# A change to a kernel

A Trainium2 kernel in Tile for eight cores. Each change is traced through the code before it is run; then its result is given, and at the end why.

## The inputs

From the reference program:

~~~python
kernel_name = 'mk_xattn_ffn_d1_seqx_r8_8c0a59'
~~~

The reference program's inputs, by name, type and shape, before any split over the cores:

~~~text
x: bfloat16 [32, 64, 128]
ctx_1024: bfloat16 [32, 64, 128]
L0_xattn_Wq: bfloat16 [128, 128]
L0_ffn_gate_W: bfloat16 [128, 8]
L0_ffn_W1: bfloat16 [8, 128, 256]
L0_ffn_b1: bfloat16 [8, 256]
L0_ffn_W2: bfloat16 [8, 256, 128]
L0_ffn_b2: bfloat16 [8, 128]
~~~

## The kernel

This version passes the check below.

~~~python
from concourse import mybir
from concourse.masks import make_identity
BF = mybir.dt.bfloat16
F32 = mybir.dt.float32
AL = mybir.AluOpType
AF = mybir.ActivationFunctionType
AX = mybir.AxisListType
NEG = -1.0e30
def input_shard_spec():
    s = (("core_a", "core_b", "hbm"), None, None)
    return {"x": s, "ctx_1024": s}
def kernel(tc, ins, outs):
    nc = tc.nc
    x, ctx = ins["x"], ins["ctx_1024"]
    out = outs[0]
    with (
        tc.sbuf_pool(name="c", bufs=1) as cp,
        tc.sbuf_pool(name="w", bufs=2) as wp,
        tc.psum_pool(name="ps", bufs=2) as pp,
        tc.psum_pool(name="pa", bufs=1) as pa,
    ):
        X = cp.tile([128, 2, 128], BF, name="X")
        C = cp.tile([128, 2, 128], BF, name="C")
        WQ = cp.tile([128, 128], BF, name="WQ")
        GW = cp.tile([128, 8], BF, name="GW")
        B1 = cp.tile([8, 256], BF, name="B1")
        B2 = cp.tile([8, 128], BF, name="B2")
        W1 = cp.tile([128, 8, 256], BF, name="W1")
        W2 = cp.tile([128, 8, 2, 128], BF, name="W2")
        nc.sync.dma_start(X[:], x[:, :, :].rearrange("(t a) s d -> (a s) t d", t=2))
        nc.scalar.dma_start(C[:], ctx[:, :, :].rearrange("(t a) s d -> (a s) t d", t=2))
        nc.sync.dma_start(WQ[:], ins["L0_xattn_Wq"][:, :])
        nc.scalar.dma_start(GW[:], ins["L0_ffn_gate_W"][:, :])
        nc.sync.dma_start(B1[:], ins["L0_ffn_b1"][:, :])
        nc.scalar.dma_start(B2[:], ins["L0_ffn_b2"][:, :])
        nc.sync.dma_start(W1[:], ins["L0_ffn_W1"][:, :, :].rearrange("e d h -> d e h"))
        nc.scalar.dma_start(
            W2[:], ins["L0_ffn_W2"][:, :, :].rearrange("e (p c) o -> p e c o", c=2)
        )
        ident = cp.tile([128, 128], BF, name="ident")
        make_identity(nc, ident[:])
        identf = cp.tile([128, 128], F32, name="identf")
        make_identity(nc, identf[:])
        mask = cp.tile([128, 128], BF, name="mask")
        nc.gpsimd.memset(mask[:], 0.0)
        nc.gpsimd.affine_select(
            out=mask[:], in_=mask[:], compare_op=AL.is_ge, fill=NEG, base=0,
            pattern=[[-1, 128]], channel_multiplier=1,
        )
        nc.gpsimd.memset(mask[64:128, 0:64], NEG)
        eps = cp.tile([128, 1], F32, name="eps")
        nc.gpsimd.memset(eps[:], 1e-5)
        WQT = cp.tile([128, 128], BF, name="WQT")
        p = pp.tile([128, 128], BF, tag="tr")
        nc.tensor.transpose(p[:], WQ[:], ident[:])
        nc.vector.tensor_copy(WQT[:], p[:])
        B1T = cp.tile([128, 2, 8], F32, name="B1T")
        NB1T = cp.tile([128, 2, 8], F32, name="NB1T")
        for c in range(2):
            p = pp.tile([128, 128], BF, tag="tr")
            nc.tensor.transpose(p[:, 0:8], B1[:].rearrange("e (p c) -> e c p", c=2)[:, c, :], ident[0:8, 0:8])
            nc.vector.tensor_copy(B1T[:, c, :], p[:, 0:8])
        ones8 = cp.tile([8, 128], F32, name="ones8")
        OUT = cp.tile([128, 2, 128], BF, name="OUT")
        ALL = cp.tile([128, 8, 256], BF, name="ALL")
        def layernorm(dst, src):
            st = wp.tile([128, 6], F32, tag="st")
            nc.vector.bn_stats(st[:], src)
            mv = wp.tile([128, 2], F32, tag="mv")
            nc.vector.bn_aggr(mv[:], st[:])
            sd = wp.tile([128, 1], F32, tag="sd")
            nc.scalar.activation(sd[:], mv[:, 1:2], AF.Sqrt, bias=eps[:])
            rs = wp.tile([128, 1], F32, tag="rs")
            nc.vector.reciprocal(rs[:], sd[:])
            nc.vector.tensor_scalar(dst, src, mv[:, 0:1], rs[:], AL.subtract, AL.mult)
        XN2T = cp.tile([128, 256], BF, name="XN2T")
        CWT = cp.tile([8, 256], BF, name="CWT")
        R = cp.tile([128, 2, 128], F32, name="R")
        XN2 = cp.tile([128, 2, 128], BF, name="XN2")
        for t in range(2):
            xn = wp.tile([128, 128], BF, tag="xn")
            layernorm(xn[:], X[:, t, :])
            p = pp.tile([128, 128], BF, tag="tr")
            nc.tensor.transpose(p[:], xn[:], ident[:])
            xnT = wp.tile([128, 128], BF, tag="xnT")
            nc.vector.tensor_copy(xnT[:], p[:])
            p = pp.tile([128, 128], BF, tag="tr")
            nc.tensor.transpose(p[:], C[:, t, :], ident[:])
            cT = wp.tile([128, 128], BF, tag="cT")
            nc.vector.tensor_copy(cT[:], p[:])
            q = pp.tile([128, 128], F32, tag="mm")
            nc.tensor.matmul(q[:], WQT[:], xnT[:], start=True, stop=True)
            qT = wp.tile([128, 128], BF, tag="qT")
            nc.vector.tensor_copy(qT[:], q[:])
            k = pp.tile([128, 128], F32, tag="mm")
            nc.tensor.matmul(k[:], WQT[:], cT[:], start=True, stop=True)
            kT = wp.tile([128, 128], BF, tag="kT")
            nc.vector.tensor_copy(kT[:], k[:])
            v = pp.tile([128, 128], F32, tag="mm")
            nc.tensor.matmul(v[:], cT[:], WQT[:], start=True, stop=True)
            V = wp.tile([128, 128], BF, tag="V")
            nc.vector.tensor_copy(V[:], v[:])
            s = pp.tile([128, 128], F32, tag="mm")
            nc.tensor.matmul(s[:], qT[:], kT[:], start=True, stop=False)
            nc.tensor.matmul(s[:], ident[:], mask[:], start=False, stop=True)
            m = wp.tile([128, 1], F32, tag="m")
            nc.vector.reduce_max(m[:], s[:], axis=AX.X)
            sc = 128.0 ** -0.5
            nm = wp.tile([128, 1], F32, tag="nm")
            nc.vector.tensor_scalar(nm[:], m[:], -sc, None, AL.mult)
            P = wp.tile([128, 128], BF, tag="P")
            Z = wp.tile([128, 1], F32, tag="Z")
            nc.scalar.activation(P[:], s[:], AF.Exp, bias=nm[:], scale=sc, accum_out=Z[:])
            rz = wp.tile([128, 1], F32, tag="rz")
            nc.vector.reciprocal(rz[:], Z[:])
            p = pp.tile([128, 128], BF, tag="tr")
            nc.tensor.transpose(p[:], P[:], ident[:])
            PT = wp.tile([128, 128], BF, tag="PT")
            nc.vector.tensor_copy(PT[:], p[:])
            o = pp.tile([128, 128], F32, tag="mm")
            nc.tensor.matmul(o[:], PT[:], V[:], start=True, stop=True)
            x1 = wp.tile([128, 128], F32, tag="x1")
            nc.vector.scalar_tensor_tensor(x1[:], o[:], rz[:], X[:, t, :], AL.mult, AL.add)
            layernorm(XN2[:, t, :], x1[:])
            nc.vector.tensor_tensor(R[:, t, :], x1[:], XN2[:, t, :], AL.add)
            p = pp.tile([128, 128], BF, tag="tr")
            nc.tensor.transpose(p[:], XN2[:, t, :], ident[:])
            nc.vector.tensor_copy(XN2T[:, t * 128 : (t + 1) * 128], p[:])
            g = pp.tile([128, 128], F32, tag="mm")
            nc.tensor.matmul(g[:, 0:8], XN2T[:, t * 128 : (t + 1) * 128], GW[:], start=True, stop=True)
            top = wp.tile([128, 8], F32, tag="top")
            nc.vector.max(top[:], g[:, 0:8])
            ng = wp.tile([128, 1], F32, tag="ng")
            nc.vector.tensor_scalar(ng[:], top[:, 0:1], -1.0, None, AL.mult)
            E = wp.tile([128, 8], F32, tag="E")
            Ez = wp.tile([128, 1], F32, tag="Ez")
            nc.scalar.activation(E[:], g[:, 0:8], AF.Exp, bias=ng[:], accum_out=Ez[:])
            M = wp.tile([128, 8], F32, tag="M")
            Ms = wp.tile([128, 1], F32, tag="Ms")
            nc.vector.scalar_tensor_tensor(M[:], g[:, 0:8], top[:, 1:2], E[:], AL.is_ge, AL.mult, accum_out=Ms[:])
            den = wp.tile([128, 1], F32, tag="den")
            nc.vector.scalar_tensor_tensor(den[:], Ez[:], 1e-8, Ms[:], AL.mult, AL.add)
            rd = wp.tile([128, 1], F32, tag="rd")
            nc.vector.reciprocal(rd[:], den[:])
            CW = wp.tile([128, 8], BF, tag="CW")
            nc.vector.tensor_scalar(CW[:], M[:], rd[:], None, AL.mult)
            p = pp.tile([128, 128], BF, tag="tr")
            nc.tensor.transpose(p[0:8, :], CW[:], ident[:])
            nc.vector.tensor_copy(CWT[:, t * 128 : (t + 1) * 128], p[0:8, :])
        sel = cp.tile([8, 8, 128], BF, name="sel")
        nc.vector.tensor_copy(sel[:], ident[0:8, 0:8].rearrange("k (e o) -> k e o", o=1).to_broadcast([8, 8, 128]))
        CWB = cp.tile([128, 8, 256], BF, name="CWB")
        o2 = [pa.tile([128, 128], F32, name=f"o2_{t}") for t in range(2)]
        for t in range(2):
            nc.tensor.matmul(o2[t][:], CWT[:, t * 128 : (t + 1) * 128], B2[:], start=True, stop=False)
        for e in range(8):
            b = pp.tile([128, 256], F32, tag="mm")
            nc.tensor.matmul(b[:], sel[:, e, :], CWT[:], start=True, stop=True)
            nc.vector.tensor_copy(CWB[:, e, :], b[:])
            for c in range(2):
                h = pp.tile([128, 256], F32, tag="h")
                nc.tensor.matmul(
                    h[:], W1[:, e, :].rearrange("d (p c) -> d c p", c=2)[:, c, :], XN2T[:], start=True, stop=True
                )
                H = wp.tile([128, 256], BF, tag="H")
                nc.scalar.activation(H[:], h[:], AF.Relu, bias=B1T[:, c, e : e + 1])
                H2 = wp.tile([128, 256], BF, tag="H2")
                nc.vector.tensor_tensor(H2[:], H[:], CWB[:, e, :], AL.mult)
                for t in range(2):
                    nc.tensor.matmul(
                        o2[t][:], H2[:, t * 128 : (t + 1) * 128], W2[:, e, c, :], start=False, stop=(e == 7 and c == 1)
                    )
        for t in range(2):
            nc.vector.tensor_tensor(OUT[:, t, :], o2[t][:], R[:, t, :], AL.add)
        with tc.collective(replica_groups=[list(range(8))], shared_outs=[ALL[:]], sems=1) as cc:
            (recv,) = cc.sems
            inc = cc.remote_dma_broadcast_einops(
                ALL[:], OUT[:].rearrange("p t d -> p (t d)"), remote_sem=recv, repeat="R p f -> S p R f"
            )
            cc.wait_inc(recv, inc, acquire=[ALL[:]])
        nc.sync.dma_start(
            out[:, :, :].rearrange("(r t a) s d -> (a s) (r t) d", r=8, t=2),
            ALL[:].rearrange("p r (t d) -> p (r t) d", t=2),
        )
~~~

## The check

Each version is built for the chip and then run in the instruction-level simulator with its race detector on. The run must end, and the outputs must be finite and agree with the reference within bounds. A version can fail by a data race, a semaphore race, a deadlock, NaN or inf, wrong values, a read of memory that it has not written, or a refusal by the build. The simulator fills memory that was never written with NaN and refuses most reads of bytes that still belong to an earlier tile. Tile gives a tile its slot at its first write; tiles of one tag take their slots in the order in which the code first writes them, while other ready work may be reordered; a deadlock over slots is found when the kernel is built. The race detector takes semaphore waits and drains, with what follows from them, as order. Queue order serves between TensorE's matmuls and transposes, except in the row-tile case below; on another engine it does not order a compute instruction's write after an earlier compute instruction's read, whatever the distance. It also counts as data races, when nothing orders them, two engines on one PSUM bank and 32-partition quadrant, reads included; two matmuls from different row tiles of one tiling mode into one bank and quadrant; and two Pool instructions in which different Q7 cores both read or both write the same 16 partitions, the cores being counted from each operand's start partition. A wait on an engine's compute instruction covers its earlier compute instructions. Most reads of SBUF or PSUM bytes last written under another tensor's name are refused, padding included.

## Change 1, to the kernel above

~~~diff
--- before.py
+++ after.py
@@ -1,11 +1,13 @@
 from concourse import mybir
-from concourse.masks import make_identity
 BF = mybir.dt.bfloat16
 F32 = mybir.dt.float32
 AL = mybir.AluOpType
 AF = mybir.ActivationFunctionType
 AX = mybir.AxisListType
+ET = mybir.EngineType
 NEG = -1.0e30
+N_WARM = 6
+DVE_RELU = {(1, 0), (2, 1), (4, 0), (5, 1), (7, 0)}
 def input_shard_spec():
     s = (("core_a", "core_b", "hbm"), None, None)
     return {"x": s, "ctx_1024": s}
@@ -13,172 +15,253 @@
     nc = tc.nc
     x, ctx = ins["x"], ins["ctx_1024"]
     out = outs[0]
+    pe, act, dve, pool, sp = nc.tensor, nc.scalar, nc.vector, nc.gpsimd, nc.sync
     with (
         tc.sbuf_pool(name="c", bufs=1) as cp,
-        tc.sbuf_pool(name="w", bufs=2) as wp,
-        tc.psum_pool(name="ps", bufs=2) as pp,
-        tc.psum_pool(name="pa", bufs=1) as pa,
+        tc.psum_pool(name="ps", bufs=1) as pp,
+        tc.manual_schedule(engines={ET.PE, ET.Activation, ET.DVE, ET.SP}),
     ):
-        X = cp.tile([128, 2, 128], BF, name="X")
-        C = cp.tile([128, 2, 128], BF, name="C")
-        WQ = cp.tile([128, 128], BF, name="WQ")
-        GW = cp.tile([128, 8], BF, name="GW")
-        B1 = cp.tile([8, 256], BF, name="B1")
-        B2 = cp.tile([8, 128], BF, name="B2")
-        W1 = cp.tile([128, 8, 256], BF, name="W1")
-        W2 = cp.tile([128, 8, 2, 128], BF, name="W2")
-        nc.sync.dma_start(X[:], x[:, :, :].rearrange("(t a) s d -> (a s) t d", t=2))
-        nc.scalar.dma_start(C[:], ctx[:, :, :].rearrange("(t a) s d -> (a s) t d", t=2))
-        nc.sync.dma_start(WQ[:], ins["L0_xattn_Wq"][:, :])
-        nc.scalar.dma_start(GW[:], ins["L0_ffn_gate_W"][:, :])
-        nc.sync.dma_start(B1[:], ins["L0_ffn_b1"][:, :])
-        nc.scalar.dma_start(B2[:], ins["L0_ffn_b2"][:, :])
-        nc.sync.dma_start(W1[:], ins["L0_ffn_W1"][:, :, :].rearrange("e d h -> d e h"))
-        nc.scalar.dma_start(
-            W2[:], ins["L0_ffn_W2"][:, :, :].rearrange("e (p c) o -> p e c o", c=2)
-        )
-        ident = cp.tile([128, 128], BF, name="ident")
-        make_identity(nc, ident[:])
-        identf = cp.tile([128, 128], F32, name="identf")
-        make_identity(nc, identf[:])
-        mask = cp.tile([128, 128], BF, name="mask")
-        nc.gpsimd.memset(mask[:], 0.0)
-        nc.gpsimd.affine_select(
-            out=mask[:], in_=mask[:], compare_op=AL.is_ge, fill=NEG, base=0,
+        def sb(name, shape, dt=BF):
+            return cp.tile(shape, dt, name=name)
+        X = sb("X", [128, 2, 128])
+        C = sb("C", [128, 2, 128])
+        WQ = sb("WQ", [128, 128])
+        GW = sb("GW", [128, 8])
+        B1 = sb("B1", [8, 256])
+        B2 = sb("B2", [1, 8, 128])
+        W1 = sb("W1", [128, 8, 256])
+        W2 = sb("W2", [128, 8, 2, 128])
+        sp.dma_start(C[:], ctx[:, :, :].rearrange("a (i t) d -> (a i) t d", t=2))
+        act.dma_start(WQ[:], ins["L0_xattn_Wq"][:, :])
+        pool.dma_start(X[:], x[:, :, :].rearrange("a (i t) d -> (a i) t d", t=2))
+        sp.dma_start(W1[:], ins["L0_ffn_W1"][:, :, :].rearrange("e d h -> d e h"))
+        sp.dma_start(B1[:], ins["L0_ffn_b1"][:, :])
+        sp.dma_start(GW[:], ins["L0_ffn_gate_W"][:, :])
+        sp.dma_start(B2[:], ins["L0_ffn_b2"][:, :].rearrange("(o e) d -> o e d", o=1))
+        sp.dma_start(W2[:], ins["L0_ffn_W2"][:, :, :].rearrange("e (p c) o -> p e c o", c=2))
+        act.preload_act_table_set("natural_log_exp_and_others")
+        ident = sb("ident", [128, 128])
+        mask = sb("mask", [128, 2, 2, 32])
+        eps = sb("eps", [128, 1], F32)
+        ones = sb("ones", [1, 128])
+        zero = sb("zero", [128, 512])
+        dve.memset(zero[:], 0.0)
+        dve.memset(ones[:], 1.0)
+        dve.memset(eps[:], 1e-5)
+        pool.memset(ident[:], 0.0)
+        pool.affine_select(
+            out=ident[:], in_=ident[:], compare_op=AL.not_equal, fill=1.0, base=0,
             pattern=[[-1, 128]], channel_multiplier=1,
         )
-        nc.gpsimd.memset(mask[64:128, 0:64], NEG)
-        eps = cp.tile([128, 1], F32, name="eps")
-        nc.gpsimd.memset(eps[:], 1e-5)
-        WQT = cp.tile([128, 128], BF, name="WQT")
-        p = pp.tile([128, 128], BF, tag="tr")
-        nc.tensor.transpose(p[:], WQ[:], ident[:])
-        nc.vector.tensor_copy(WQT[:], p[:])
-        B1T = cp.tile([128, 2, 8], F32, name="B1T")
-        NB1T = cp.tile([128, 2, 8], F32, name="NB1T")
+        pool.memset(mask[:], 0.0)
+        for b in range(4):
+            m = mask[32 * b : 32 * b + 32]
+            pool.affine_select(
+                out=m, in_=m, compare_op=AL.is_ge, fill=NEG, base=0,
+                pattern=[[1, 2], [-1, 2], [-2, 32]], channel_multiplier=2,
+            )
+        def ps(tag, bufs, dt=F32):
+            return pp.tile([128, 512 if dt == F32 else 1024], dt, tag=tag, bufs=bufs, name=tag)
+        def h_(dt=F32):
+            return ps("h", 3, dt)
+        def y_(dt=F32):
+            return ps("y", 4, dt)
+        warm = ps("o", 1)
+        for _ in range(N_WARM):
+            pe.matmul(warm[:], zero[:, 0:128], zero[:], start=True, stop=True)
+        cTp = h_(BF)
+        for t in range(2):
+            pe.transpose(cTp[:, t * 128 : t * 128 + 128], C[:, t, :], ident[:])
+        Mp = y_()
+        pe.matmul(Mp[:, 0:128], WQ[:], WQ[:], start=True, stop=True)
+        WTp = y_(BF)
+        pe.transpose(WTp[:, 0:128], WQ[:], ident[:])
+        M = sb("M", [128, 128])
+        act.activation(M[:], Mp[:, 0:128], AF.Copy, scale=128.0**-0.5)
+        cT = sb("cT", [128, 4, 2, 32])
+        dve.tensor_copy(cT[:].rearrange("d b u i -> d u b i"), cTp[:, 0:256].rearrange("d (u b i) -> d u b i", u=2, b=4))
+        WQT = sb("WQT", [128, 128])
+        act.copy(WQT[:], WTp[:, 0:128])
+        st = sb("st", [128, 2, 6], F32)
+        mv = sb("mv", [128, 2, 2], F32)
+        lv = sb("lv", [128, 2], F32)
+        rs = sb("rs", [128, 2], F32)
+        XN = sb("XN", [128, 2, 128])
+        for t in range(2):
+            dve.bn_stats(st[:, t, :], X[:, t, :])
+        for t in range(2):
+            dve.bn_aggr(mv[:, t, :], st[:, t, :])
+        act.activation(lv[:], mv[:, :, 1], AF.Ln, bias=eps[:])
+        act.activation(rs[:], lv[:], AF.Exp, scale=-0.5)
+        Gp = h_()
+        pe.matmul(Gp[:, 0:256], M[:], cT[:].rearrange("d b u i -> d (b u i)"), start=True, stop=True)
+        Vp = y_()
+        for b in range(4):
+            pe.matmul(Vp[0:64, 128 * b : 128 * b + 128], cT[:, b].rearrange("d u i -> d (u i)"), WQT[:], start=True, stop=True)
+        G = sb("G", [128, 256])
+        dve.tensor_copy(G[:], Gp[:, 0:256])
+        for t in range(2):
+            dve.tensor_scalar(XN[:, t, :], X[:, t, :], mv[:, t, 0:1], rs[:, t : t + 1], AL.subtract, AL.mult)
+        xTp = h_(BF)
+        for t in range(2):
+            pe.transpose(xTp[:, t * 128 : t * 128 + 128], XN[:, t, :], ident[:])
+        xT = sb("xT", [128, 2, 128])
+        dve.tensor_copy(xT[:], xTp[:, 0:256])
+        V = sb("V", [64, 4, 129])
+        dve.memset(V[:, :, 128:129], 1.0)
+        act.copy(V[:, :, 0:128], Vp[0:64, :].rearrange("k (b d) -> k b d", b=4))
+        Sp = y_()
+        pe.matmul(Sp[:, 0:128], ident[:], mask[:].rearrange("p t u i -> p (t u i)"), start=True, stop=False, skip_group_check=True)
+        for t in range(2):
+            for b in range(4):
+                pe.matmul(
+                    Sp[32 * b : 32 * b + 32, 64 * t : 64 * t + 64], xT[:, t, 32 * b : 32 * b + 32], G[:, 64 * b : 64 * b + 64],
+                    start=False, stop=True, skip_group_check=True,
+                )
+        nm = sb("nm", [128, 2], F32)
+        dve.tensor_reduce(nm[:], Sp[:, 0:128].rearrange("p (t k) -> p t k", t=2), axis=AX.X, op=AL.max, negate=True)
+        P = sb("P", [128, 2, 64])
+        for t in range(2):
+            act.activation(P[:, t, :], Sp[:, 64 * t : 64 * t + 64], AF.Exp, bias=nm[:, t : t + 1])
+        PTp = h_(BF)
+        for t in range(2):
+            pe.transpose(PTp[0:64, t * 128 : t * 128 + 128], P[:, t, :], ident[:])
+        PT = sb("PT", [64, 2, 128])
+        dve.tensor_copy(PT[:], PTp[0:64, 0:256])
+        Op = y_()
+        for t in range(2):
+            for b in range(4):
+                pe.matmul(
+                    Op[32 * b : 32 * b + 32, 129 * t : 129 * t + 129], PT[:, t, 32 * b : 32 * b + 32], V[:, b, :],
+                    start=True, stop=True,
+                )
+        Ov = Op[:, 0:258].rearrange("p (t k) -> p t k", t=2)
+        rz = sb("rz", [128, 2], F32)
+        dve.reciprocal(rz[:], Ov[:, :, 128])
+        x1 = sb("x1", [128, 2, 128], F32)
+        st2 = sb("st2", [128, 2, 6], F32)
+        mv2 = sb("mv2", [128, 2, 2], F32)
+        lv2 = sb("lv2", [128, 2], F32)
+        rs2 = sb("rs2", [128, 2], F32)
+        XN2 = sb("XN2", [128, 2, 128])
+        for t in range(2):
+            dve.scalar_tensor_tensor(x1[:, t, :], Ov[:, t, 0:128], rz[:, t : t + 1], X[:, t, :], AL.mult, AL.add)
+        for t in range(2):
+            dve.bn_stats(st2[:, t, :], x1[:, t, :])
+        for t in range(2):
+            dve.bn_aggr(mv2[:, t, :], st2[:, t, :])
+        act.activation(lv2[:], mv2[:, :, 1], AF.Ln, bias=eps[:])
+        act.activation(rs2[:], lv2[:], AF.Exp, scale=-0.5)
+        for t in range(2):
+            dve.tensor_scalar(XN2[:, t, :], x1[:, t, :], mv2[:, t, 0:1], rs2[:, t : t + 1], AL.subtract, AL.mult)
+        B1p = h_(BF)
         for c in range(2):
-            p = pp.tile([128, 128], BF, tag="tr")
-            nc.tensor.transpose(p[:, 0:8], B1[:].rearrange("e (p c) -> e c p", c=2)[:, c, :], ident[0:8, 0:8])
-            nc.vector.tensor_copy(B1T[:, c, :], p[:, 0:8])
-        ones8 = cp.tile([8, 128], F32, name="ones8")
-        OUT = cp.tile([128, 2, 128], BF, name="OUT")
-        ALL = cp.tile([128, 8, 256], BF, name="ALL")
-        def layernorm(dst, src):
-            st = wp.tile([128, 6], F32, tag="st")
-            nc.vector.bn_stats(st[:], src)
-            mv = wp.tile([128, 2], F32, tag="mv")
-            nc.vector.bn_aggr(mv[:], st[:])
-            sd = wp.tile([128, 1], F32, tag="sd")
-            nc.scalar.activation(sd[:], mv[:, 1:2], AF.Sqrt, bias=eps[:])
-            rs = wp.tile([128, 1], F32, tag="rs")
-            nc.vector.reciprocal(rs[:], sd[:])
-            nc.vector.tensor_scalar(dst, src, mv[:, 0:1], rs[:], AL.subtract, AL.mult)
-        XN2T = cp.tile([128, 256], BF, name="XN2T")
-        CWT = cp.tile([8, 256], BF, name="CWT")
-        R = cp.tile([128, 2, 128], F32, name="R")
-        XN2 = cp.tile([128, 2, 128], BF, name="XN2")
-        for t in range(2):
-            xn = wp.tile([128, 128], BF, tag="xn")
-            layernorm(xn[:], X[:, t, :])
-            p = pp.tile([128, 128], BF, tag="tr")
-            nc.tensor.transpose(p[:], xn[:], ident[:])
-            xnT = wp.tile([128, 128], BF, tag="xnT")
-            nc.vector.tensor_copy(xnT[:], p[:])
-            p = pp.tile([128, 128], BF, tag="tr")
-            nc.tensor.transpose(p[:], C[:, t, :], ident[:])
-            cT = wp.tile([128, 128], BF, tag="cT")
-            nc.vector.tensor_copy(cT[:], p[:])
-            q = pp.tile([128, 128], F32, tag="mm")
-            nc.tensor.matmul(q[:], WQT[:], xnT[:], start=True, stop=True)
-            qT = wp.tile([128, 128], BF, tag="qT")
-            nc.vector.tensor_copy(qT[:], q[:])
-            k = pp.tile([128, 128], F32, tag="mm")
-            nc.tensor.matmul(k[:], WQT[:], cT[:], start=True, stop=True)
-            kT = wp.tile([128, 128], BF, tag="kT")
-            nc.vector.tensor_copy(kT[:], k[:])
-            v = pp.tile([128, 128], F32, tag="mm")
-            nc.tensor.matmul(v[:], cT[:], WQT[:], start=True, stop=True)
-            V = wp.tile([128, 128], BF, tag="V")
-            nc.vector.tensor_copy(V[:], v[:])
-            s = pp.tile([128, 128], F32, tag="mm")
-            nc.tensor.matmul(s[:], qT[:], kT[:], start=True, stop=False)
-            nc.tensor.matmul(s[:], ident[:], mask[:], start=False, stop=True)
-            m = wp.tile([128, 1], F32, tag="m")
-            nc.vector.reduce_max(m[:], s[:], axis=AX.X)
-            sc = 128.0 ** -0.5
-            nm = wp.tile([128, 1], F32, tag="nm")
-            nc.vector.tensor_scalar(nm[:], m[:], -sc, None, AL.mult)
-            P = wp.tile([128, 128], BF, tag="P")
-            Z = wp.tile([128, 1], F32, tag="Z")
-            nc.scalar.activation(P[:], s[:], AF.Exp, bias=nm[:], scale=sc, accum_out=Z[:])
-            rz = wp.tile([128, 1], F32, tag="rz")
-            nc.vector.reciprocal(rz[:], Z[:])
-            p = pp.tile([128, 128], BF, tag="tr")
-            nc.tensor.transpose(p[:], P[:], ident[:])
-            PT = wp.tile([128, 128], BF, tag="PT")
-            nc.vector.tensor_copy(PT[:], p[:])
-            o = pp.tile([128, 128], F32, tag="mm")
-            nc.tensor.matmul(o[:], PT[:], V[:], start=True, stop=True)
-            x1 = wp.tile([128, 128], F32, tag="x1")
-            nc.vector.scalar_tensor_tensor(x1[:], o[:], rz[:], X[:, t, :], AL.mult, AL.add)
-            layernorm(XN2[:, t, :], x1[:])
-            nc.vector.tensor_tensor(R[:, t, :], x1[:], XN2[:, t, :], AL.add)
-            p = pp.tile([128, 128], BF, tag="tr")
-            nc.tensor.transpose(p[:], XN2[:, t, :], ident[:])
-            nc.vector.tensor_copy(XN2T[:, t * 128 : (t + 1) * 128], p[:])
-            g = pp.tile([128, 128], F32, tag="mm")
-            nc.tensor.matmul(g[:, 0:8], XN2T[:, t * 128 : (t + 1) * 128], GW[:], start=True, stop=True)
-            top = wp.tile([128, 8], F32, tag="top")
-            nc.vector.max(top[:], g[:, 0:8])
-            ng = wp.tile([128, 1], F32, tag="ng")
-            nc.vector.tensor_scalar(ng[:], top[:, 0:1], -1.0, None, AL.mult)
-            E = wp.tile([128, 8], F32, tag="E")
-            Ez = wp.tile([128, 1], F32, tag="Ez")
-            nc.scalar.activation(E[:], g[:, 0:8], AF.Exp, bias=ng[:], accum_out=Ez[:])
-            M = wp.tile([128, 8], F32, tag="M")
-            Ms = wp.tile([128, 1], F32, tag="Ms")
-            nc.vector.scalar_tensor_tensor(M[:], g[:, 0:8], top[:, 1:2], E[:], AL.is_ge, AL.mult, accum_out=Ms[:])
-            den = wp.tile([128, 1], F32, tag="den")
-            nc.vector.scalar_tensor_tensor(den[:], Ez[:], 1e-8, Ms[:], AL.mult, AL.add)
-            rd = wp.tile([128, 1], F32, tag="rd")
-            nc.vector.reciprocal(rd[:], den[:])
-            CW = wp.tile([128, 8], BF, tag="CW")
-            nc.vector.tensor_scalar(CW[:], M[:], rd[:], None, AL.mult)
-            p = pp.tile([128, 128], BF, tag="tr")
-            nc.tensor.transpose(p[0:8, :], CW[:], ident[:])
-            nc.vector.tensor_copy(CWT[:, t * 128 : (t + 1) * 128], p[0:8, :])
-        sel = cp.tile([8, 8, 128], BF, name="sel")
-        nc.vector.tensor_copy(sel[:], ident[0:8, 0:8].rearrange("k (e o) -> k e o", o=1).to_broadcast([8, 8, 128]))
-        CWB = cp.tile([128, 8, 256], BF, name="CWB")
-        o2 = [pa.tile([128, 128], F32, name=f"o2_{t}") for t in range(2)]
-        for t in range(2):
-            nc.tensor.matmul(o2[t][:], CWT[:, t * 128 : (t + 1) * 128], B2[:], start=True, stop=False)
-        for e in range(8):
-            b = pp.tile([128, 256], F32, tag="mm")
-            nc.tensor.matmul(b[:], sel[:, e, :], CWT[:], start=True, stop=True)
-            nc.vector.tensor_copy(CWB[:, e, :], b[:])
+            pe.transpose(B1p[:, c * 8 : c * 8 + 8], B1[:].rearrange("e (p c) -> e c p", c=2)[:, c, :], ident[0:8, 0:8])
+        B1T = sb("B1T", [128, 2, 8], F32)
+        act.copy(B1T[:], B1p[:, 0:16])
+        x2Tp = h_(BF)
+        for t in range(2):
+            pe.transpose(x2Tp[:, t * 128 : t * 128 + 128], XN2[:, t, :], ident[:])
+        x2T = sb("x2T", [128, 256])
+        dve.tensor_copy(x2T[:], x2Tp[:, 0:256])
+        H = [sb(f"H{e}", [128, 2, 256]) for e in range(8)]
+        Z = [[sb(f"Z{g}{t}", [128, 4, 128]) for t in range(2)] for g in range(2)]
+        R = sb("R", [128, 2, 128], F32)
+        OUT = sb("OUT", [128, 2, 128])
+        ALL = sb("ALL", [128, 8, 256])
+        W1c = W1[:].rearrange("d e (p c) -> d e c p", c=2)
+        o2 = None
+        CW = sb("CW", [128, 2, 8], F32)
+        def w1(e):
+            hp = h_()
             for c in range(2):
-                h = pp.tile([128, 256], F32, tag="h")
-                nc.tensor.matmul(
-                    h[:], W1[:, e, :].rearrange("d (p c) -> d c p", c=2)[:, c, :], XN2T[:], start=True, stop=True
-                )
-                H = wp.tile([128, 256], BF, tag="H")
-                nc.scalar.activation(H[:], h[:], AF.Relu, bias=B1T[:, c, e : e + 1])
-                H2 = wp.tile([128, 256], BF, tag="H2")
-                nc.vector.tensor_tensor(H2[:], H[:], CWB[:, e, :], AL.mult)
-                for t in range(2):
-                    nc.tensor.matmul(
-                        o2[t][:], H2[:, t * 128 : (t + 1) * 128], W2[:, e, c, :], start=False, stop=(e == 7 and c == 1)
+                pe.matmul(hp[:, 256 * c : 256 * c + 256], W1c[:, e, c, :], x2T[:], start=True, stop=True)
+            for c in range(2):
+                if (e, c) in DVE_RELU:
+                    dve.tensor_scalar(H[e][:, c, :], hp[:, 256 * c : 256 * c + 256], B1T[:, c, e : e + 1], 0.0, AL.add, AL.max)
+                else:
+                    act.activation(H[e][:, c, :], hp[:, 256 * c : 256 * c + 256], AF.Relu, bias=B1T[:, c, e : e + 1])
+        yt = {}
+        def ystart(g):
+            for t in range(2):
+                yt[g, t] = y_()
+                pe.matmul(
+                    yt[g, t][:], ones[:], B2[:, 4 * g : 4 * g + 4, :].rearrange("o e d -> o (e d)"),
+                    start=True, stop=False, skip_group_check=True,
+                )
+        def w2(e):
+            g, j = divmod(e, 4)
+            for t in range(2):
+                for c in range(2):
+                    pe.matmul(
+                        yt[g, t][:, 128 * j : 128 * j + 128], H[e][:, c, 128 * t : 128 * t + 128], W2[:, e, c, :],
+                        start=False, stop=True, skip_group_check=True,
                     )
-        for t in range(2):
-            nc.vector.tensor_tensor(OUT[:, t, :], o2[t][:], R[:, t, :], AL.add)
+        def scale(g):
+            for t in range(2):
+                dve.tensor_tensor(
+                    Z[g][t][:], yt[g, t][:].rearrange("p (e d) -> p e d", e=4),
+                    CW[:, t, 4 * g : 4 * g + 4].rearrange("p (e o) -> p e o", o=1).to_broadcast([128, 4, 128]), AL.mult,
+                )
+        def ysum(g):
+            for t in range(2):
+                for j in range(4):
+                    pe.matmul(
+                        o2[:, 128 * t : 128 * t + 128], ident[:], Z[g][t][:, j, :],
+                        start=(g == 0 and j == 0 and t == 0), stop=True, skip_group_check=True,
+                    )
+        lg = y_()
+        w1(0)
+        for t in range(2):
+            pe.matmul(lg[:, 8 * t : 8 * t + 8], x2T[:, 128 * t : 128 * t + 128], GW[:], start=True, stop=True)
+        lgv = lg[:, 0:16].rearrange("p (t e) -> p t e", t=2)
+        top = sb("top", [128, 2, 8], F32)
+        D = sb("D", [128, 2, 8], F32)
+        E = sb("E", [128, 2, 8], F32)
+        K = sb("K", [128, 2, 8], F32)
+        Zs = sb("Zs", [128, 2], F32)
+        Ms = sb("Ms", [128, 2], F32)
+        den = sb("den", [128, 2], F32)
+        rd = sb("rd", [128, 2], F32)
+        for t in range(2):
+            dve.max(top[:, t, :], lgv[:, t, :])
+        dve.tensor_tensor(D[:], lgv, top[:, :, 0:1].to_broadcast([128, 2, 8]), AL.subtract)
+        dve.tensor_tensor(K[:], lgv, top[:, :, 1:2].to_broadcast([128, 2, 8]), AL.is_ge)
+        act.activation(E[:], D[:], AF.Exp)
+        w1(1)
+        ystart(0)
+        w2(0)
+        w1(2)
+        dve.tensor_tensor(K[:], K[:], E[:], AL.mult)
+        dve.tensor_reduce(Zs[:], E[:], axis=AX.X, op=AL.add)
+        dve.tensor_reduce(Ms[:], K[:], axis=AX.X, op=AL.add)
+        w2(1)
+        w1(3)
+        dve.scalar_tensor_tensor(den[:], Zs[:], 1e-8, Ms[:], AL.mult, AL.add)
+        dve.reciprocal(rd[:], den[:])
+        dve.tensor_tensor(CW[:], K[:], rd[:].rearrange("p (t o) -> p t o", o=1).to_broadcast([128, 2, 8]), AL.mult)
+        w2(2)
+        w1(4)
+        ystart(1)
+        w2(3)
+        w1(5)
+        scale(0)
+        w2(4)
+        w1(6)
+        pool.tensor_tensor(R[:], x1[:], XN2[:], AL.add)
+        w2(5)
+        w1(7)
+        o2 = ps("o", 1)
+        ysum(0)
+        w2(6)
+        w2(7)
+        scale(1)
+        ysum(1)
+        dve.tensor_tensor(OUT[:], o2[:, 0:256].rearrange("p (t d) -> p t d", t=2), R[:], AL.add)
         with tc.collective(replica_groups=[list(range(8))], shared_outs=[ALL[:]], sems=1) as cc:
             (recv,) = cc.sems
             inc = cc.remote_dma_broadcast_einops(
                 ALL[:], OUT[:].rearrange("p t d -> p (t d)"), remote_sem=recv, repeat="R p f -> S p R f"
             )
             cc.wait_inc(recv, inc, acquire=[ALL[:]])
-        nc.sync.dma_start(
-            out[:, :, :].rearrange("(r t a) s d -> (a s) (r t) d", r=8, t=2),
-            ALL[:].rearrange("p r (t d) -> p (r t) d", t=2),
-        )
+        sp.dma_start(out[:, :, :].rearrange("(r a) (i t) d -> (a i) r (t d)", r=8, t=2), ALL[:])
~~~

### Trace

1. Hunks in order.
- Header: `make_identity` import dropped; `ET`, `N_WARM`, `DVE_RELU` added.
- Pools: one SBUF pool; one PSUM pool with tags `h` (3), `y` (4), `o` (1); `manual_schedule` on PE, ACT, DVE, SP.
- Loads: X and C become `(a i) t d`; B2 becomes `[1, 8, 128]`; X is issued from Pool.
- Constants: `ident` and a 4-D `mask` on Pool; `zero`, `ones`, `eps` on DVE; table preload; six warm matmuls on `o`.
- Attention: M = WQ.T·WQ, per-batch scores in `Sp`, values with a ones column, output in `Op`.
- Norms: Ln then Exp replace Sqrt and reciprocal.
- Experts: `w1`, `ystart`, `w2`, `scale`, `ysum`, interleaved by hand; R moves to Pool.
- Output: the DMA pattern changes; the collective is kept.

2. PSUM space. `ps` gives 512 fp32 or 1024 bf16, 2 KiB each way, so one bank per tile. 3 + 4 + 1 = 8 banks, exactly the eight per partition. W1, W2, ALL, H and Z at 4, 4, 4, 8 and 4 KiB per partition are the main SBUF users, far from the limit.

3. Can the slots deadlock? `h` order: cTp, Gp, xTp, PTp, B1p, x2Tp, then hp0 to hp7. PTp takes cTp's slot, which the cT copy frees earlier in the code. hp3 takes hp0's slot, whose two Relus are emitted within `w1(0)`. hp7 takes hp4's, likewise. `y` order: Mp, WTp, Vp, Sp, Op, lg, yt00, yt01, yt10, yt11. Op needs Mp's reader, the M activation; yt00 needs Vp's copy; yt01 needs P's two activations; yt10 needs the x1 ops on Op; yt11 needs the two D/K reads of lg. Every releasing reader precedes the new first write in the code. `o`: warm has only PE writers, and `o2` is written at `ysum(0)`. Running all engines in code order is therefore a valid schedule, and no cycle exists.

4. Layouts. x is `[4, 64, 128]` per core. Partition = 32a + i, token = 2i + t. cTp column = 128u + 32b + i; the copy reads `(u b i)` and writes into `d b u i`, so `cT[:, b]` holds 64 keys in order (u, i). G column = 64b + 32u + i. For b=0,t=0, Sp[0:32, 0:64] takes xT[:,0,0:32] against G[:,0:64]; for b=3,t=1, Sp[96:128, 64:128] takes xT[:,1,96:128] against G[:,192:256]. Batches match.

5. Mask. Per block the predicate is 2p + t − u − 2i' ≥ 0, that is query ≥ key in token order. The mask columns (t u i) coincide with Sp's 64t + 32u + i. Cross-batch masking is no longer needed, since only own-batch keys are scored. The builder's partition index for a block starting at 32b is taken as relative to that operand, with `base=0` for all four blocks. The Trainium skill does not state this, and the four identical calls make sense only that way.

6. Do Pool's cores race on the mask? `pool.memset(mask[:], 0.0)` writes partitions 32–47 from core 2, and the block b=1 select writes them from core 0. These overlap. The Trainium skill's GPSIMD page requires a wait on the producer's semaphore in such a case. Tile tracks the RAW and WAW pair and emits all semaphores; Pool is outside the manually scheduled set. The four selects touch disjoint blocks.

7. Written-bits in Sp. The mask matmul with `start=True` covers 128 columns in all four quadrants and sets their bits. The eight score matmuls use `start=False` and add. All have K=128, so there is one row tile; they differ in column tile, and the same-row-tile condition holds.

8. Op. K=64 at row 0 for every matmul, `start=True` each. The t=1 start clears the quadrant's bits but not the data, and no t=0 group continues. 258 columns fit one bank. Column 128 of V, memset to 1.0, gives the softmax sum. Vp's four starts and lg's two are likewise complete groups.

9. Algebra. The old scores are xn·WQ^T·WQ·c^T·128^-0.5. M symmetric gives G = M·c^T with the scale folded in by the Copy activation. `nm` is the negated max of scaled, masked scores; the diagonal key keeps each row finite. V = c·WQ^T as before. Ln's argument is var + 1e-5, positive.

10. Experts. `ystart` writes b2 over all 512 columns via K=1, setting the bits; `w2` adds in four 128-column parts. The K=1 matmul uses another tiling mode than K=128, and queue order serves on PE. `scale` multiplies by CW, so b2 is weighted too. CW is written before `scale(0)` in DVE order, and z's broadcast shape is `[128, 4, 128]`. Each such op has a single PSUM input, as VectorE requires.

11. ysum. Only g=0, t=0, j=0 starts, clearing the whole bank, warm's bits included. t=1, j=0 finds clear bits in columns 128–255 and overwrites; the remaining ones add. As the Trainium skill's PSUM page states, a matmul without `first_mm` overwrites where the bit is clear, so no zeroed seed is needed. The closure sees `o2 = ps("o", 1)` because the assignment is in the enclosing kernel before the first call.

12. Does one hp bank meet two engines? For e=1, DVE reads c=0 and ACT reads c=1 of one bank, in every quadrant. That would collide if unordered. Tile serializes any same-bank pair of two engines within a tensor, so a semaphore separates them; code order keeps this acyclic. The same holds for Sp between the DVE reduce and ACT's Exp.

13. Operand legality. Pool's R reads `x1` and `XN2`, both SBUF. Transposes write bf16 into bf16 tiles with even counts. `act.copy(B1T[:], B1p[:, 0:16])` and the xT and PT copies pair 3-D with 2-D patterns of equal count; whether the builder compares ranks is not in the printed lines. The names `preload_act_table_set`, `negate=True` and per-tile `bufs` are also unseen.

14. First reads. V column 128 is memset before Op; H is written by both c in `w1(e)` before `w2(e)`; `ones` and `zero` precede their matmuls; all of XN2 and x1 precede R. No unwritten byte is read.

15. Output. Partition stride for (a i) merges: 8192 = 32·256. r steps four batches, (t d) is 256 contiguous. ALL's row r holds core r's `p (t d)`, which agrees with the store.

16. Weighing. No certain fault was found. The riskiest new access is the split Relu read of one hp bank, closed by Tile's same-bank serialization; the residual doubt is the unseen builder behaviour of step 13 and bf16 rounding of M near gate ties. The forecast is a pass.

Verdict before the run: it passes the check (chance of passing: 77 in 100).

### Result

The version passed the check.

## Why change 1 passed

A near version was refused by the build:

~~~text
AssertionError: matmul: the stationary operand (lhsT) lowers to [[256, 128], [128, 2], [1, 32]], which must be a [K, M] pattern with exactly one free dimension (got 3 dims including the partition dim); slice or rearrange lhsT so its free dims merge (the compiler back end: "RHS AP can only have one free dimension")
~~~

From that version to this one:

~~~diff
--- before.py
+++ after.py
@@ -79,6 +79,6 @@
         M = sb("M", [128, 128])
         act.activation(M[:], Mp[:, 0:128], AF.Copy, scale=128.0**-0.5)
-        cT = sb("cT", [128, 2, 128])
-        dve.tensor_copy(cT[:], cTp[:, 0:256])
+        cT = sb("cT", [128, 4, 2, 32])
+        dve.tensor_copy(cT[:].rearrange("d b u i -> d u b i"), cTp[:, 0:256].rearrange("d (u b i) -> d u b i", u=2, b=4))
         WQT = sb("WQT", [128, 128])
         act.copy(WQT[:], WTp[:, 0:128])
@@ -95,10 +95,9 @@
         act.activation(rs[:], lv[:], AF.Exp, scale=-0.5)
         Gp = h_()
-        pe.matmul(Gp[:, 0:256], M[:], cT[:].rearrange("d t p -> d (t p)"), start=True, stop=True)
+        pe.matmul(Gp[:, 0:256], M[:], cT[:].rearrange("d b u i -> d (b u i)"), start=True, stop=True)
         Vp = y_()
-        cTb = cT[:].rearrange("d u (b i) -> d b u i", b=4)
         for b in range(4):
-            pe.matmul(Vp[0:64, 128 * b : 128 * b + 128], cTb[:, b], WQT[:], start=True, stop=True)
-        G = sb("G", [128, 2, 128])
+            pe.matmul(Vp[0:64, 128 * b : 128 * b + 128], cT[:, b].rearrange("d u i -> d (u i)"), WQT[:], start=True, stop=True)
+        G = sb("G", [128, 256])
         dve.tensor_copy(G[:], Gp[:, 0:256])
         for t in range(2):
@@ -114,9 +113,8 @@
         Sp = y_()
         pe.matmul(Sp[:, 0:128], ident[:], mask[:].rearrange("p t u i -> p (t u i)"), start=True, stop=False, skip_group_check=True)
-        Gb = G[:].rearrange("d u (b i) -> d b u i", b=4)
         for t in range(2):
             for b in range(4):
                 pe.matmul(
-                    Sp[32 * b : 32 * b + 32, 64 * t : 64 * t + 64], xT[:, t, 32 * b : 32 * b + 32], Gb[:, b],
+                    Sp[32 * b : 32 * b + 32, 64 * t : 64 * t + 64], xT[:, t, 32 * b : 32 * b + 32], G[:, 64 * b : 64 * b + 64],
                     start=False, stop=True, skip_group_check=True,
                 )
~~~

The change computes values per batch, so the stationary operand of the `Vp` matmuls is a 64-key subset of `cT`: two u groups of 32 keys. That is where it could most easily have broken.

The near version kept `cT` as `[128, 2, 128]` and passed `cTb[:, b]`. The u step of 128 and i step of 1 cannot merge. The message prints exactly this pattern, `[[256, 128], [128, 2], [1, 32]]`, and states the deciding rule: the stationary operand must be a [K, M] pattern with exactly one free dimension.

Here `cT = sb("cT", [128, 4, 2, 32])` puts batch outermost. The `dve.tensor_copy` with `"d b u i -> d u b i"` does the permutation while evacuating PSUM. In `cT[:, b].rearrange("d u i -> d (u i)")` u steps 32 over a run of 32, so it merges into one run of 64.

G inherits the batch-major order, since `Gp` streams `"d (b u i)"`. The score matmul must therefore take `G[:, 64 * b : 64 * b + 64]`, whose (u, i) key order agrees with the mask and with the V rows. A strided stationary operand such as `W1c[:, e, c, :]` steps by 2 but has one free dimension, so it is legal too.

On a chip. No chip run of this version is shown, and a pass in the simulator leaves that open.

The trace in hindsight. The forecast was right. Step 4 decided the layout: it traced `cT[:, b]` as 64 keys in (u, i) order and G columns as 64b + 32u + i, but only for matching values. Step 13 checked operand legality without asking whether each stationary operand has one free dimension, the fault that the near version met; step 16 ranked the split Relu reads as riskiest instead.

Step 5 rested on a guess that `affine_select` counts partitions from its operand's start; the passing values support it. Step 13 left open the rank mismatch in the copies, `preload_act_table_set`, `negate=True` and per-tile `bufs`; the build and run accept them.

To carry over. When a matmul is split per batch, check that each stationary slice merges to one free dimension. If it does not, permute during the PSUM evacuation and re-index every operand that inherits the new order.
